# A change to a kernel

A Trainium2 kernel in Tile. Each change is traced through the code before it is run; then its result is given, and at the end why.

## The kernel

This version passes the check below.

~~~python
from contextlib import ExitStack
import concourse.bass as bass
import concourse.tile as tile
from concourse import mybir
from concourse.masks import make_identity
from concourse._compat import with_exitstack
FP = mybir.dt.float32
BF = mybir.dt.bfloat16
I32 = mybir.dt.int32
AF = mybir.ActivationFunctionType
OP = mybir.AluOpType
AX = mybir.AxisListType
NEG = -1.0e30
EPS = 1.0e-5
LEAD = 40
@with_exitstack
def kernel_body(
    ctx: ExitStack,
    tc: tile.TileContext,
    x: bass.AP,
    adj: bass.AP,
    w0: bass.AP,
    a0: bass.AP,
    w1: bass.AP,
    a1: bass.AP,
    w2: bass.AP,
    a2: bass.AP,
    mlp1_w: bass.AP,
    mlp1_b: bass.AP,
    mlp2_w: bass.AP,
    mlp2_b: bass.AP,
    w_fc: bass.AP,
    a_fc: bass.AP,
    w_hand: bass.AP,
    a_hand: bass.AP,
    out: bass.AP,
):
    nc = tc.nc
    B, N, F = x.shape
    P = 128
    NT = N // P
    KF = F // P
    H = mlp1_w.shape[1]
    KH = H // P
    NH = a2.shape[0]
    D = F // NH
    const = ctx.enter_context(tc.tile_pool(name="const", bufs=1))
    work = ctx.enter_context(tc.tile_pool(name="work", bufs=2))
    psum = ctx.enter_context(tc.tile_pool(name="psum", bufs=1, space=bass.MemoryType.PSUM))
    def bank_tr():
        return psum.tile([P, NT, P], FP, tag="tr", name="tr", bufs=3)
    def bank_mm():
        return psum.tile([P, N], FP, tag="mm", name="mm", bufs=2)
    def bank_av():
        return psum.tile([P, N], FP, tag="av", name="av", bufs=3)
    ident = const.tile([P, P], FP, name="ident")
    make_identity(nc, ident)
    neg_half = const.tile([P, NT], FP, name="neg_half")
    nc.vector.memset(neg_half, -0.5)
    minus1 = const.tile([P, 1], FP, name="minus1")
    nc.vector.memset(minus1, -1.0)
    def load_x(b):
        t = work.tile([P, NT, F], FP, tag="x", name="x", bufs=4)
        nc.sync.dma_start(t, x[b].rearrange("(t p) f -> p t f", p=P))
        return t
    xts = {0: load_x(0), 1: load_x(1)}
    adj_sb = work.tile([P, NT, N], I32, tag="u", name="adj", bufs=3)
    nc.sync.dma_start(adj_sb, adj.rearrange("(t p) j -> p t j", p=P))
    m_pos = const.tile([P, NT, N], BF, name="m_pos")
    nc.vector.tensor_scalar(m_pos, adj_sb, 0.0, NEG, op0=OP.is_le, op1=OP.mult)
    m_nz = const.tile([P, NT, N], BF, name="m_nz")
    nc.vector.tensor_scalar(m_nz, adj_sb, 0.0, NEG, op0=OP.is_equal, op1=OP.mult)
    m_self = const.tile([P, NT, N], BF, name="m_self")
    nc.gpsimd.affine_select(
        out=m_self, in_=m_pos, pattern=[[P, NT], [-1, N]], base=0, channel_multiplier=1,
        compare_op=OP.not_equal, fill=0.0,
    )
    row_nz = const.tile([P, NT], FP, name="row_nz")
    nc.vector.tensor_reduce(row_nz, m_nz, AX.X, OP.max)
    nc.vector.tensor_scalar(row_nz, row_nz, -0.5, None, op0=OP.is_gt)
    def load_w(w, name, extra):
        kt, cols = w.shape[0] // P, w.shape[1]
        t = const.tile([P, kt, cols + extra], FP, name=name)
        nc.sync.dma_start(t[:, :, :cols], w.rearrange("(k p) f -> p k f", p=P))
        return t
    def project(dst, wt, a_cols, cols):
        kt, ft, n = wt.shape[1], cols // P, dst.shape[2]
        for k in range(kt):
            p = bank_tr()
            for f in range(ft):
                nc.tensor.transpose(p[:, f, :], wt[:, k, f * P:(f + 1) * P], ident)
            wT = work.tile([P, NT, P], FP, tag="e", name="wT", bufs=4)
            nc.scalar.copy(wT[:, :ft, :], p[:, :ft, :])
            q = bank_mm()
            for f in range(ft):
                nc.tensor.matmul(q[:, :n], wT[:, f, :], a_cols[:, f, :], start=(f == 0), stop=(f == ft - 1))
            nc.vector.tensor_copy(dst[:, k, :], q[:, :n])
    def load_a(a, name):
        ft = a.shape[0] // (2 * P)
        t = const.tile([P, ft, 2], FP, name=name)
        for s in range(2):
            nc.sync.dma_start(
                t[:, :, s:s + 1],
                a[s * ft * P:(s + 1) * ft * P, :].rearrange("(t p) o -> p t o", p=P),
            )
        return t
    W0 = load_w(w0, "W0", 2)
    project(W0[:, :, F:], W0, load_a(a0, "A0"), F)
    W1 = load_w(w1, "W1", 2)
    project(W1[:, :, F:], W1, load_a(a1, "A1"), F)
    W2 = load_w(w2, "W2", 2 * NH)
    A2 = const.tile([P, KF, 2 * NH], FP, name="A2")
    nc.vector.memset(A2, 0.0)
    for h in range(NH):
        t, r = divmod(h * D, P)
        for s in range(2):
            nc.sync.dma_start(
                A2[r:r + D, t, s * NH + h:s * NH + h + 1],
                a2[h:h + 1, s * D:(s + 1) * D].rearrange("o d -> d o"),
            )
    project(W2[:, :, F:], W2, A2, F)
    WM1 = load_w(mlp1_w, "WM1", 0)
    WFC = load_w(w_fc, "WFC", 2)
    project(WFC[:, :, H:], WFC, load_a(a_fc, "AFC"), H)
    WM2 = load_w(mlp2_w, "WM2", 0)
    WHA = load_w(w_hand, "WHA", 2)
    project(WHA[:, :, F:], WHA, load_a(a_hand, "AHA"), F)
    b1 = const.tile([P, KH], FP, name="b1")
    b2 = const.tile([P, KF], FP, name="b2")
    with nc.allow_non_contiguous_dma(reason="bias vectors onto partitions"):
        nc.sync.dma_start(b1, mlp1_b.rearrange("(t p) -> p t", p=P))
        nc.sync.dma_start(b2, mlp2_b.rearrange("(t p) -> p t", p=P))
    def small(shape, name):
        return work.tile([P] + shape, FP, tag=name, name=name, bufs=4)
    def norm_t(xt):
        st = small([NT, 6], "st")
        mv = small([NT, 2], "mv")
        for t in range(NT):
            nc.vector.bn_stats(st[:, t, :], xt[:, t, :])
            nc.vector.bn_aggr(mv[:, t, :], st[:, t, :])
        ve = small([NT], "ve")
        nc.gpsimd.tensor_scalar_add(ve, mv[:, :, 1], EPS)
        rs = small([NT], "rs")
        nc.gpsimd.tensor_tensor(rs, ve, neg_half, OP.pow)
        yield
        xn = work.tile([P, NT, F], FP, tag="xn", name="xn")
        for t in range(NT):
            nc.vector.tensor_scalar(
                xn[:, t, :], xt[:, t, :], mv[:, t, 0:1], rs[:, t:t + 1], op0=OP.subtract, op1=OP.mult
            )
        hT = work.tile([P, KF, N], FP, tag="hT", name="hT")
        for k in range(KF):
            p = bank_tr()
            for t in range(NT):
                nc.tensor.transpose(p[:, t, :], xn[:, t, k * P:(k + 1) * P], ident)
            nc.scalar.activation(hT[:, k, :], p.rearrange("p t i -> p (t i)"), AF.Relu)
        yield
        return hT
    def linear(inT, w, cols):
        kt = inT.shape[1]
        hs = work.tile([P, NT, cols], FP, tag="hs", name="hs")
        for t in range(NT):
            n = min(cols, N)
            p = bank_mm()
            for k in range(kt):
                nc.tensor.matmul(
                    p[:, :n], inT[:, k, t * P:(t + 1) * P], w[:, k, :n], start=(k == 0), stop=(k == kt - 1)
                )
            if t % 2 == 0:
                nc.scalar.copy(hs[:, t, :n], p[:, :n])
            else:
                nc.vector.tensor_copy(hs[:, t, :n], p[:, :n])
            yield
        if cols > N:
            r = cols - N
            p = bank_mm()
            for t in range(NT):
                for k in range(kt):
                    nc.tensor.matmul(
                        p[:, t * r:(t + 1) * r], inT[:, k, t * P:(t + 1) * P], w[:, k, N:],
                        start=(k == 0), stop=(k == kt - 1),
                    )
            nc.vector.tensor_copy(hs[:, :, N:], p[:, :NT * r].rearrange("p (t r) -> p t r", r=r))
        return hs
    def linear_t(inT, w, bias, name):
        kt, ft = inT.shape[1], w.shape[2] // P
        o = work.tile([P, ft, N], FP, tag=name, name=name, bufs=2)
        for f in range(ft):
            p = bank_mm()
            for k in range(kt):
                nc.tensor.matmul(p, w[:, k, f * P:(f + 1) * P], inT[:, k, :], start=(k == 0), stop=(k == kt - 1))
            nc.scalar.activation(o[:, f, :], p, AF.Relu, bias=bias[:, f:f + 1])
            yield
        return o
    def attention(hs, i_col, j_col, alpha, mask):
        s_i = hs[:, :, i_col]
        p = bank_tr()
        for t in range(NT):
            nc.tensor.transpose(p[:, t, :], hs[:, t, j_col:j_col + 1].to_broadcast([P, P]), ident)
        sj = work.tile([P, N], FP, tag="sj", name="sj", bufs=3)
        nc.scalar.copy(sj, p.rearrange("p t i -> p (t i)"))
        yield
        asi = small([NT], "asi")
        nc.vector.tensor_scalar_mul(asi, s_i, alpha)
        nz = small([NT], "nz")
        nm = small([NT], "nm")
        if mask is None:
            mx = small([1], "mx1")
            nc.vector.tensor_reduce(mx, sj, AX.X, OP.max)
            nc.vector.tensor_scalar(nz, s_i, mx, -1.0, op0=OP.add, op1=OP.mult)
            rows = [sj] * NT
        else:
            u = work.tile([P, NT, N], FP, tag="u", name="u", bufs=3)
            for t in range(NT):
                nc.gpsimd.tensor_add(u[:, t, :], sj, mask[:, t, :])
            mx = small([NT], "mx")
            nc.vector.tensor_reduce(mx, u, AX.X, OP.max)
            nc.vector.scalar_tensor_tensor(nz, mx, -1.0, s_i, op0=OP.mult, op1=OP.subtract)
            rows = [u[:, t, :] for t in range(NT)]
        nc.vector.scalar_tensor_tensor(nm, nz, alpha, nz, op0=OP.mult, op1=OP.min)
        yield
        w = work.tile([P, NT, N], FP, tag="w", name="w")
        den = small([NT], "den")
        for t in range(NT):
            e = work.tile([P, N], FP, tag="e", name="e", bufs=4)
            nc.scalar.activation(e, rows[t], AF.Identity, bias=asi[:, t:t + 1], scale=alpha)
            nc.vector.scalar_tensor_tensor(e, rows[t], hs[:, t, i_col:i_col + 1], e, op0=OP.add, op1=OP.max)
            nc.scalar.activation(w[:, t, :], e, AF.Exp, bias=nm[:, t:t + 1], accum_out=den[:, t:t + 1])
            if t % 2:
                yield
        rden = small([NT], "rden")
        nc.vector.reciprocal(rden, den)
        wT = work.tile([P, NT, N], FP, tag="wT", name="wT")
        for j in range(NT):
            p = bank_tr()
            for t in range(NT):
                nc.tensor.transpose(p[:, t, :], w[:, t, j * P:(j + 1) * P], ident)
            src = p.rearrange("p t i -> p (t i)")
            if j % 2 == 0:
                nc.vector.tensor_copy(wT[:, j, :], src)
            else:
                nc.scalar.copy(wT[:, j, :], src)
            if j % 2:
                yield
        return wT, rden
    def aggregate(p, wT, hs, t, c0, c1):
        for j in range(NT):
            nc.tensor.matmul(
                p, wT[:, j, t * P:(t + 1) * P], hs[:, j, c0:c1], start=(j == 0), stop=(j == NT - 1)
            )
    def ytile():
        return work.tile([P, N], FP, tag="y", name="y", bufs=8)
    def etile():
        return work.tile([P, N], FP, tag="el", name="el", bufs=4)
    def elu_plus1(y, twice):
        q = etile()
        nc.vector.tensor_scalar_min(q, y, 0.0)
        nc.scalar.activation(q, q, AF.Exp)
        if twice:
            nc.scalar.activation(q, q, AF.Exp, bias=minus1)
        nc.vector.scalar_tensor_tensor(y, y, 0.0, q, op0=OP.max, op1=OP.add)
    TP = N // F
    def averages(wT, rden, hs, t0):
        p = bank_av()
        for i in range(TP):
            aggregate(p[:, i * F:(i + 1) * F], wT, hs, t0 + i, 0, F)
        y = ytile()
        for i in range(TP):
            s = rden[:, t0 + i:t0 + i + 1]
            nc.vector.tensor_scalar_mul(y[:, i * F:(i + 1) * F], p[:, i * F:(i + 1) * F], s)
        return y
    def rows_of(xt, t0):
        return xt[:, t0:t0 + TP, :].rearrange("p t f -> p (t f)")
    def layer0(xt):
        hs = yield from linear((yield from norm_t(xt)), W0, F + 2)
        wT, rden = yield from attention(hs, F, F + 1, 0.2, m_self)
        for t0 in range(0, NT, TP):
            y = averages(wT, rden, hs, t0)
            elu_plus1(y, False)
            xr = rows_of(xt, t0)
            nc.vector.scalar_tensor_tensor(xr, y, -1.0, xr, op0=OP.add, op1=OP.add)
            yield
    def layer1(xt):
        hs = yield from linear((yield from norm_t(xt)), W1, F + 2)
        wT, rden = yield from attention(hs, F, F + 1, 0.01, m_nz)
        for t0 in range(0, NT, TP):
            y = averages(wT, rden, hs, t0)
            xr = rows_of(xt, t0)
            nc.vector.scalar_tensor_tensor(xr, y, 0.0, xr, op0=OP.max, op1=OP.add)
            yield
    def layer2(xt):
        hs = yield from linear((yield from norm_t(xt)), W2, F + 2 * NH)
        ys = [ytile() for _ in range(0, NT, TP)]
        for h in range(NH):
            wT, rden = yield from attention(hs, F + h, F + NH + h, 0.2, m_nz)
            rz = small([NT], "rz")
            nc.vector.tensor_mul(rz, rden, row_nz)
            p = bank_av()
            for t in range(NT):
                aggregate(p[:, t * D:(t + 1) * D], wT, hs, t, h * D, (h + 1) * D)
            for i, y in enumerate(ys):
                t0 = i * TP
                nc.vector.tensor_mul(
                    y.rearrange("p (t f) -> p t f", f=F)[:, :, h * D:(h + 1) * D],
                    p[:, t0 * D:(t0 + TP) * D].rearrange("p (t d) -> p t d", d=D),
                    rz[:, t0:t0 + TP].unsqueeze(2).to_broadcast([P, TP, D]),
                )
            yield
        for i, y in enumerate(ys):
            elu_plus1(y, False)
            xr = rows_of(xt, i * TP)
            nc.vector.scalar_tensor_tensor(xr, y, -1.0, xr, op0=OP.add, op1=OP.add)
            yield
    def layer3(xt):
        oT = yield from linear_t((yield from norm_t(xt)), WM1, b1, "oT")
        hs = yield from linear(oT, WFC, H + 2)
        wT, rden = yield from attention(hs, H, H + 1, 0.2, None)
        ys = []
        for t in range(NT):
            p = bank_av()
            aggregate(p, wT, hs, t, 0, H)
            y = ytile()
            nc.vector.tensor_scalar_mul(y, p, rden[:, t:t + 1])
            elu_plus1(y, True)
            ys.append(y)
            yield
        for f in range(KH):
            p = bank_tr()
            for t in range(NT):
                nc.tensor.transpose(p[:, t, :], ys[t][:, f * P:(f + 1) * P], ident)
            nc.vector.scalar_tensor_tensor(
                oT[:, f, :], p.rearrange("p t i -> p (t i)"), -1.0, oT[:, f, :], op0=OP.add, op1=OP.add
            )
        yield
        rT = yield from linear_t(oT, WM2, b2, "rT")
        hs = yield from linear(rT, WHA, F + 2)
        wT, rden = yield from attention(hs, F, F + 1, 0.2, m_pos)
        for t0 in range(0, NT, TP):
            y = averages(wT, rden, hs, t0)
            elu_plus1(y, True)
            p = bank_tr()
            pf = p.rearrange("p t i -> p (t i)")
            for i in range(TP):
                for k in range(KF):
                    nc.tensor.transpose(
                        p[:, i * KF + k, :], rT[:, k, (t0 + i) * P:(t0 + i + 1) * P], ident
                    )
            nc.vector.scalar_tensor_tensor(y, pf, -1.0, y, op0=OP.add, op1=OP.add)
            xr = rows_of(xt, t0)
            nc.vector.scalar_tensor_tensor(xr, y, 0.0, xr, op0=OP.max, op1=OP.add)
            yield
    def batch(b):
        xt = xts.pop(b)
        if b + 2 < B:
            xts[b + 2] = load_x(b + 2)
        for layer in (layer0, layer1, layer2, layer3):
            yield from layer(xt)
        nc.sync.dma_start(out[b].rearrange("(t p) f -> p t f", p=P), xt)
    def stream(first):
        for b in range(first, B, 2):
            yield from batch(b)
    lead, trail = stream(0), stream(1)
    for _ in range(LEAD):
        next(lead)
    live = [lead, trail]
    while live:
        for g in list(live):
            if next(g, live) is live:
                live.remove(g)
_INS = [
    "x", "adj", "L0_gnn_W", "L0_gnn_a", "L1_gnn_W", "L1_gnn_a", "L2_gnn_W", "L2_gnn_a",
    "L3_gnn_mlp1_w", "L3_gnn_mlp1_b", "L3_gnn_mlp2_w", "L3_gnn_mlp2_b",
    "L3_gnn_W_fc", "L3_gnn_a_fc", "L3_gnn_W_hand", "L3_gnn_a_hand",
]
def kernel(**inputs):
    import numpy as _np
    import concourse.bacc as _bacc
    from concourse.bass_utils import run_bass_kernel_spmd as _run
    nc = _bacc.Bacc("TRN2", target_bir_lowering=False, num_devices=1)
    arrays, args = {}, []
    for name in _INS:
        a = _np.ascontiguousarray(inputs[name])
        arrays[f"in_{name}_dram"] = a
        args.append(
            nc.dram_tensor(f"in_{name}_dram", a.shape, mybir.dt.from_np(a.dtype), kind="ExternalInput").ap()
        )
    args.append(nc.dram_tensor("out_0_dram", arrays["in_x_dram"].shape, FP, kind="ExternalOutput").ap())
    with tile.TileContext(nc) as tc:
        kernel_body(tc, *args)
    r = _run(nc, [arrays], core_ids=[0])
    return r.results[0]["out_0_dram"]
~~~

## The check

Each version is built for the chip and then run in the instruction-level simulator with its race detector on. The run must end, and the outputs must be finite and agree with the reference within bounds. A version can fail by a data race, a semaphore race, a deadlock, NaN or inf, wrong values, a read of memory that it has not written, or a refusal by the build. The simulator fills memory that was never written with NaN and refuses most reads of bytes that still belong to an earlier tile. Tile gives a tile its slot at its first write; tiles of one tag take their slots in the order in which the code first writes them, while other ready work may be reordered; a deadlock over slots is found when the kernel is built. The race detector takes semaphore waits and drains, with what follows from them, as order. Queue order serves between TensorE's matmuls and transposes, except in the row-tile case below; on another engine it does not order a compute instruction's write after an earlier compute instruction's read, whatever the distance. It also counts as data races, when nothing orders them, two engines on one PSUM bank and 32-partition quadrant, reads included; two matmuls from different row tiles of one tiling mode into one bank and quadrant; and two Pool instructions in which different Q7 cores both read or both write the same 16 partitions, the cores being counted from each operand's start partition. A wait on an engine's compute instruction covers its earlier compute instructions. Most reads of SBUF or PSUM bytes last written under another tensor's name are refused, padding included.

## Change 1, to the kernel above

~~~diff
--- before.py
+++ after.py
@@ -12,7 +12,8 @@
 AX = mybir.AxisListType
 NEG = -1.0e30
 EPS = 1.0e-5
-LEAD = 40
+NS = 3
+LEAD = 36
 @with_exitstack
 def kernel_body(
     ctx: ExitStack,
@@ -48,11 +49,11 @@
     work = ctx.enter_context(tc.tile_pool(name="work", bufs=2))
     psum = ctx.enter_context(tc.tile_pool(name="psum", bufs=1, space=bass.MemoryType.PSUM))
     def bank_tr():
-        return psum.tile([P, NT, P], FP, tag="tr", name="tr", bufs=3)
+        return psum.tile([P, NT, P], FP, tag="tr", name="tr", bufs=4)
     def bank_mm():
         return psum.tile([P, N], FP, tag="mm", name="mm", bufs=2)
     def bank_av():
-        return psum.tile([P, N], FP, tag="av", name="av", bufs=3)
+        return psum.tile([P, N], FP, tag="av", name="av", bufs=2)
     ident = const.tile([P, P], FP, name="ident")
     make_identity(nc, ident)
     neg_half = const.tile([P, NT], FP, name="neg_half")
@@ -60,11 +61,11 @@
     minus1 = const.tile([P, 1], FP, name="minus1")
     nc.vector.memset(minus1, -1.0)
     def load_x(b):
-        t = work.tile([P, NT, F], FP, tag="x", name="x", bufs=4)
+        t = work.tile([P, NT, F], FP, tag="x", name="x", bufs=5)
         nc.sync.dma_start(t, x[b].rearrange("(t p) f -> p t f", p=P))
         return t
-    xts = {0: load_x(0), 1: load_x(1)}
-    adj_sb = work.tile([P, NT, N], I32, tag="u", name="adj", bufs=3)
+    xts = {b: load_x(b) for b in range(NS)}
+    adj_sb = work.tile([P, NT, N], I32, tag="u", name="adj", bufs=4)
     nc.sync.dma_start(adj_sb, adj.rearrange("(t p) j -> p t j", p=P))
     m_pos = const.tile([P, NT, N], BF, name="m_pos")
     nc.vector.tensor_scalar(m_pos, adj_sb, 0.0, NEG, op0=OP.is_le, op1=OP.mult)
@@ -158,7 +159,7 @@
         return hT
     def linear(inT, w, cols):
         kt = inT.shape[1]
-        hs = work.tile([P, NT, cols], FP, tag="hs", name="hs")
+        hs = work.tile([P, NT, cols], FP, tag="hs", name="hs", bufs=NS)
         for t in range(NT):
             n = min(cols, N)
             p = bank_mm()
@@ -192,7 +193,7 @@
             nc.scalar.activation(o[:, f, :], p, AF.Relu, bias=bias[:, f:f + 1])
             yield
         return o
-    def attention(hs, i_col, j_col, alpha, mask):
+    def logits(hs, i_col, j_col, alpha, mask):
         s_i = hs[:, :, i_col]
         p = bank_tr()
         for t in range(NT):
@@ -209,8 +210,9 @@
             nc.vector.tensor_reduce(mx, sj, AX.X, OP.max)
             nc.vector.tensor_scalar(nz, s_i, mx, -1.0, op0=OP.add, op1=OP.mult)
             rows = [sj] * NT
+            u = work.tile([P, NT, N], FP, tag="u", name="w", bufs=4)
         else:
-            u = work.tile([P, NT, N], FP, tag="u", name="u", bufs=3)
+            u = work.tile([P, NT, N], FP, tag="u", name="u", bufs=4)
             for t in range(NT):
                 nc.gpsimd.tensor_add(u[:, t, :], sj, mask[:, t, :])
             mx = small([NT], "mx")
@@ -219,7 +221,8 @@
             rows = [u[:, t, :] for t in range(NT)]
         nc.vector.scalar_tensor_tensor(nm, nz, alpha, nz, op0=OP.mult, op1=OP.min)
         yield
-        w = work.tile([P, NT, N], FP, tag="w", name="w")
+        return rows, u, asi, nm
+    def weights(hs, i_col, alpha, rows, w, asi, nm):
         den = small([NT], "den")
         for t in range(NT):
             e = work.tile([P, N], FP, tag="e", name="e", bufs=4)
@@ -243,6 +246,9 @@
             if j % 2:
                 yield
         return wT, rden
+    def attention(hs, i_col, j_col, alpha, mask):
+        lg = yield from logits(hs, i_col, j_col, alpha, mask)
+        return (yield from weights(hs, i_col, alpha, *lg))
     def aggregate(p, wT, hs, t, c0, c1):
         for j in range(NT):
             nc.tensor.matmul(
@@ -251,7 +257,7 @@
     def ytile():
         return work.tile([P, N], FP, tag="y", name="y", bufs=8)
     def etile():
-        return work.tile([P, N], FP, tag="el", name="el", bufs=4)
+        return work.tile([P, N], FP, tag="el", name="el", bufs=3)
     def elu_plus1(y, twice):
         q = etile()
         nc.vector.tensor_scalar_min(q, y, 0.0)
@@ -291,8 +297,12 @@
     def layer2(xt):
         hs = yield from linear((yield from norm_t(xt)), W2, F + 2 * NH)
         ys = [ytile() for _ in range(0, NT, TP)]
+        ahead = yield from logits(hs, F, F + NH, 0.2, m_nz)
         for h in range(NH):
-            wT, rden = yield from attention(hs, F + h, F + NH + h, 0.2, m_nz)
+            lg = ahead
+            if h + 1 < NH:
+                ahead = yield from logits(hs, F + h + 1, F + NH + h + 1, 0.2, m_nz)
+            wT, rden = yield from weights(hs, F + h, 0.2, *lg)
             rz = small([NT], "rz")
             nc.vector.tensor_mul(rz, rden, row_nz)
             p = bank_av()
@@ -351,18 +361,21 @@
             yield
     def batch(b):
         xt = xts.pop(b)
-        if b + 2 < B:
-            xts[b + 2] = load_x(b + 2)
         for layer in (layer0, layer1, layer2, layer3):
+            if layer is layer3 and b + NS < B:
+                xts[b + NS] = load_x(b + NS)
             yield from layer(xt)
         nc.sync.dma_start(out[b].rearrange("(t p) f -> p t f", p=P), xt)
     def stream(first):
-        for b in range(first, B, 2):
+        for b in range(first, B, NS):
             yield from batch(b)
-    lead, trail = stream(0), stream(1)
-    for _ in range(LEAD):
-        next(lead)
-    live = [lead, trail]
+    live = []
+    for i in range(NS):
+        live.append(stream(i))
+        if i + 1 < NS:
+            for _ in range(LEAD):
+                for g in live:
+                    next(g)
     while live:
         for g in list(live):
             if next(g, live) is live:
~~~

### Trace

1. The hunks in order.
   - `NS = 3`, `LEAD = 36`.
   - PSUM: `tr` 3 to 4 buffers, `av` 3 to 2.
   - `x` 4 to 5 buffers; `xts` preloads three batches; `adj` and `u` go to 4 buffers.
   - `hs` gets `bufs=NS`.
   - `attention` is split into `logits` and `weights`. Tag `w` disappears, and the exponentials go into the `u` tile.
   - `el` 4 to 3.
   - `layer2` computes the next head's logits ahead.
   - `load_x(b + NS)` moves to the start of layer3; streams stride by `NS`; the start-up loop is new.
   - Unchanged: `xn`, `hT`, `wT`, `oT`, `rT` at 2, `sj` at 3, `y` at 8, small tags at 4.

2. Shapes. `inputs` does not print them. `[P, NT, P]` must fit one bank, so N is at most 512. The trace takes N=512, F=256, H=512, NH=4: NT=4, KF=2, KH=4, TP=2. PSUM is 4+2+2 = 8 banks, exactly the eight that exist.

3. Does SBUF still fit? Bytes per partition in `work`: x 20480, u 32768, hs 3*8224=24672, xn 8192, hT 8192, sj 6144, wT 16384, e 8192, oT 16384, rT 8192, y 16384, el 6144, smalls about 1792, together 173920. `const`: masks 12288, W0/W1/WHA about 6240, W2 2112, WM1 4096, WFC 8224, WM2 4096, remainder about 900, near 37950. The total is about 211870 against about 208 KiB. It fits by about 1 KiB, and the cut of `el` looks sized for these very shapes.

4. Does writing the exponential into `u` destroy a row still needed? For row t, `nc.scalar.activation(e, rows[t], AF.Identity, ...)` and `scalar_tensor_tensor(e, rows[t], ...)` read it first. The Exp then reads `e` and writes `w[:, t, :]`. Row t is not read as a logit again, and Tile orders the write behind the reads. With `mask is None` the rows are `sj`, and all four rows of the separate `u` tile are written before the transposes. No stale bytes.

5. Is the `*lg` order right? `return rows, u, asi, nm` meets `weights(hs, i_col, alpha, rows, w, asi, nm)`. Head h uses column F+h in both halves, and F+NH+h in `logits`. It closes.

6. Yields per batch. `norm_t` 2, `linear` 4, attention 2+2+2 = 6. Layer0 is 2+4+6+2 = 14, layer1 14. Layer2 is 2+4, then 2 for the first logits, 3*2 for the rest, 4*(4+1), then 2: 36. Layer3 is 2+4+4+6+4+1+2+4+6+2 = 35. The sum is 99. Numbering segments from 0, layers start at 0, 14, 28 and 64.

7. Offsets. `for g in live: next(g)` runs 36 rounds with stream 0, then 36 with streams 0 and 1. When stream 0 begins segment q, stream 1 is at q-36 and stream 2 at q-72. Within a round the order is 0, 1, 2.

8. Do `y` slots run out? Layer3 holds four in segments 80–84. The other streams then stand at 44–48 (layer2, two) and 8–12 (at most one). Seven of eight.

9. Do `u`, `asi` and `nm` run out? Two are live in one stream only during segments 36–57 or so, 22 long, below the smallest spacing (99-72 = 27). So 2+1+1 = 4, exactly the buffers. `hs` is one per stream, three.

10. Does `wT` run out with 2? It is live in 10–13, 24–27, 40–42, 47–49, 54–56, 59–61, 78–83, 95–98. All three streams meet only with stream 0 at 83, stream 1 at 47 and stream 2 at 11. Stream 0 issues its last `aggregate` before stream 1's first write that round, so two slots serve in code order.

11. Does `x` run out? Loads 0–2 take three slots; b=3 and b=4 take two; b=5 follows stream 0's first output. `xts[b + NS]` is popped by the same stream. It closes.

12. Does `hT` run out with its 2 buffers? It is written in the second segment of `norm_t` and read through the following four: live 1–5, 15–19, 29–33, 65–69. Set stream 0 in its second batch:
   - q=100: stream 0 is at segment 1 and writes `hT` (slot one).
   - q=101: stream 0 runs linear t=0; stream 1, at 65, writes `hT` (slot two); stream 2, at 29, needs a third. Stream 0 still has t=1, 2, 3 to read, and stream 1 all of `linear_t`.

13. Can reordering free a slot? The `mm` tag decides. Code order of first writes after that point: q=102: stream 0 t=1, stream 1 f=0, stream 2 t=0 (segment 30). q=103: stream 0 t=2, and so on. Stream 2's t=0 matmul reads `inT`, its own `hT`, which has no slot. First writes of one tag keep code order, so stream 0's t=2 and t=3 tiles cannot come first, nor stream 1's f=1 to 3. Those matmuls are the remaining readers that must finish before either held `hT` slot is released.

14. The cycle: stream 2's `hT` waits for release of stream 0's or stream 1's `hT`; each waits for later `mm` tiles; those wait behind stream 2's `mm` tile; that waits for stream 2's `hT`. The spare `tr` buffers do not touch it. The earlier code, with two streams, never had three `hT` live.

15. What it rests on: B of at least 4 and NH=4. With NH=8, layer2 has 64 segments, so two streams can each hold two `u` and `asi` while the third holds one, five against four; that too threatens slots.

16. Weighing: data flow, PSUM count and SBUF fit close. The three-stream overlap on `hT` with two buffers is fixed by code order, not by timing, and would be found while building. The forecast is a slot deadlock; the reserve is for the unprinted shapes.

Verdict before the run: it deadlocks (chance of passing: 17 in 100).

### Result

The version deadlocked.

~~~text
DeadlockException: Deadlock detected!
Tile x_4282 (needed by I-4283, InstDMACopy from kernel.py::65) is waiting for a slot of tag 'x' (without tag= or offset=, a tile's tag is its name) of pool 'work' (bufs=5); all of that tag's slots are held by x_1227, x_2315, x_3462, x_75, x_77.
Tile hT_2373 (needed by I-2379, InstActivation from kernel.py::157) is waiting for a slot of tag 'hT' (without tag= or offset=, a tile's tag is its name) of pool 'work' (bufs=2); all of that tag's slots are held by hT_2302, hT_2355.
If the tiles on a line above must be live at the same time, raise bufs= for their tag or give some of them another tag.
  line 401, in kernel: with tile.TileContext(nc) as tc:
~~~

## Trying a fix

Steps 12 to 14 found it: `hT_2302` and `hT_2355` are the two held slots, `hT_2373` the third tile. The `x_4282` line follows from the stall. SBUF lacks room for a third 4096-byte `hT`; 99 segments over three streams call for 33, not 36.

~~~diff
--- before.py
+++ after.py
@@ -14,5 +14,5 @@
 EPS = 1.0e-5
 NS = 3
-LEAD = 36
+LEAD = 33
 @with_exitstack
 def kernel_body(
~~~

Streams now stand at r, r+33 and r+66. `hT` lives in 1-5, 15-19, 29-33 and 65-69, so at most two coincide; `wT` also peaks at two, `u` at four, `y` at six or fewer. `x` reaches exactly five at each load, and each later load follows a release. No space is added. The risk left is the SBUF margin of about 1 KiB, or a fault that the deadlock hid. Chance of passing: 87 in 100.

The patched version passed the check.

The run confirms that spacing 33 builds and passes, with three streams and every other hunk kept; it was not run on a chip. The patch cures the fault for the check and gives up none of the change. "exactly five at each load" is false: when batch 3 is loaded, in segment 64 of stream 0, four `x` tiles are live. The byte count was not tested. The offsets hold for these shapes; a larger NH needs a new count.

## Why change 1 failed

The rule is the check's own: tiles of one tag are first written in the order of the code. Where the tiles live in code order outnumber `bufs`, the build can go on only if a holder's remaining uses can be ordered without anything that waits behind the blocked tile. Here they cannot, because the last readers of both held `hT` tiles need `mm` tiles queued behind stream 2's, whose matmul reads the blocked `hT`. Before the change two streams ran, and each holds at most one `hT`, so the pool's `bufs=2` sufficed at any `LEAD`.

On a chip. The build stops while the instructions are being ordered, so no program exists and nothing reaches a chip.

The trace in hindsight. Steps 12 to 14 decided it. Step 10 is false: "All three streams meet only with stream 0 at 83". They also meet at 96 (streams 1 and 2 at 60 and 24) and at 97 (61 and 25). There stream 1's aggregate at 61 likely frees a slot; the message names no wT wait. In the patched version no three `wT` intervals meet. Step 9's "segments 36–57 or so" recounts as 37–55, which leaves its conclusion standing. Step 11's closing holds as a count in code order. The result settles step 15's doubt that B is at least 4; its NH=8 variant was not run.

To carry over. When the number or the spacing of interleaved generator streams changes, lay each tag's live segments against every stream offset, including the wrap into the next batch, and count the overlaps against `bufs`. Where they exceed it, check whether the remaining uses of every holder need something queued behind the blocked tile, such as a tile of another tag; if one holder can finish without it, a slot comes free.
